# A change to a kernel

A Trainium2 kernel in raw Bass. Each change is traced through the code before it is run; then its result is given, and at the end why.

## The inputs

From the reference program:

~~~python
kernel_name = 'mk_seq_preln_d1_jaxref_r8_23dd58'
~~~

The reference program's inputs, by name, type and shape:

~~~text
L0_attn_hidden: float32 [8, 512, 128]
L0_attn_w_norm_in: float32 [128]
L0_attn_w_in_proj: float32 [128, 1544]
L0_attn_conv_w: float32 [256, 1, 4]
L0_attn_conv_b: float32 [256]
L0_attn_w_dt: float32 [8, 256]
L0_attn_b_dt: float32 [256]
L0_attn_A_log: float32 [8]
L0_attn_D: float32 [8]
L0_attn_w_norm_out: float32 [256]
L0_attn_w_out_proj: float32 [256, 128]
L0_ffn_gate_w: float32 [128, 4]
L0_ffn_gate_b: float32 [4]
L0_ffn_sw1: float32 [2, 128, 512]
L0_ffn_sb1: float32 [2, 512]
L0_ffn_sw2: float32 [2, 512, 128]
L0_ffn_sb2: float32 [2, 128]
L0_ffn_rw1: float32 [4, 128, 512]
L0_ffn_rb1: float32 [4, 512]
L0_ffn_rw2: float32 [4, 512, 128]
L0_ffn_rb2: float32 [4, 128]
~~~

## The kernel

This version passes the check below. Parts that the changes do not touch are left out, as marked.

~~~python
from contextlib import ExitStack
import numpy as np
import concourse.bass as bass
from concourse import mybir
ALU = mybir.AluOpType
ACT = mybir.ActivationFunctionType
AX_X = mybir.AxisListType.X
F32 = mybir.dt.float32
F32R = mybir.dt.float32r
BF16 = mybir.dt.bfloat16
P = 128
NCH = 4
SEQ = NCH * P
DI = 256
NB = DI // P
NH = 8
NP = NH // 2
HD = DI // NH
NS = 64
NG = 6
NE = 4
NF = 4
NBLK = NG * NF
TAPS = 4
RING = 3
LAG = 2
CHUNKS_FROM = 12
LATE = 4
LN_EPS = 1e-5
RMS_EPS = float(np.finfo(np.float32).eps)
CLAMP = 30.0
MASKED = -1e30
Z0, DT0, X0, B0, C0, WCOLS = 0, 256, 512, 768, 1280, 1792
def nth(s, per, k):
    if isinstance(s, int) and s * per + k <= 0:
        return None
    return s * per + k
def is_seq(s, n):
    return isinstance(s, int) and s == n
def build(nc, a, out):
# ... lines 41 to 43 left out
    with ExitStack() as ctx:
        def sb(name, shape, dt=F32):
            return ctx.enter_context(nc.sbuf_tensor(name, shape, dt))
        def sem(name):
            return ctx.enter_context(nc.semaphore(name))
        bank = [ctx.enter_context(nc.psum_tensor(f"bank{i}", [P, 512], F32)) for i in range(8)]
        HID = bank[0:2]
        FOUT = bank[2]
        TR = bank[3]
        MAIN = bank[4:8]
        TR_BF = TR[:, 0:256].bitcast(BF16)
        B2_BF = MAIN[2][:, 0:256].bitcast(BF16)
        ident = sb("ident", [P, P])
        ident_bf = sb("ident_bf", [P, P], BF16)
        ones = sb("ones", [P, P])
        upto = sb("upto", [P, P])
        mask = sb("mask", [P, NP, P], BF16)
        pick_head = sb("pick_head", [3 * NH, NH, P], BF16)
        minus_head = sb("minus_head", [3 * NH, NH, P], BF16)
        pick_expert = sb("pick_expert", [3 * NE, NE, P], BF16)
        lower = sb("lower", [P, NE, NE])
        carrier = sb("carrier", [P, RING + 1])
        half = sb("half", [P, 8])
        BT = sb("BT", [P, NP, SEQ])
        CT = sb("CT", [P, NP, SEQ])
# ... lines 69 to 96 left out
        wf_raw = late[:].rearrange("p (a n f) -> p a n f", a=2, n=NG)
        used = [0]
        def late_part(n):
            used[0] += n
            return late[:, used[0] - n:used[0]]
        w1h = sb("w1h", [P, NG, 512], F32R)
        w1l = sb("w1l", [P, NG, 512], F32R)
        w2h = sb("w2h", [P, NG, NF, P], F32R)
        w2l = sb("w2l", [P, NG, NF, P], F32R)
# ... lines 106 to 108 left out
        v1 = sb("v1", [P, 2, NCH])
        rs1 = sb("rs1", [P, 2, NCH])
# ... lines 111 to 116 left out
        xpad = sb("xpad", [P, NB, TAPS - 1 + SEQ])
# ... lines 118 to 135 left out
        state = sb("state", [P, NP, 2 * HD])
# ... lines 137 to 170 left out
        acc = late_part(SEQ)
        term = late_part(SEQ)
        out_t = late_part(NCH * P).rearrange("p (c d) -> p c d", c=NCH)
        def f(ap):
            return ap.bitcast(F32)
        rows_in, win_in, wdt_in, wf_in, small_in = (sem(n) for n in ("rows_in", "win_in", "wdt_in", "wf_in", "small_in"))
        zeros_set, consts_set, tables_set = sem("zeros_set"), sem("consts_set"), sem("tables_set")
        cols_psum, cols_set, w_scaled, wdtT_psum, wdtT_set = (sem(n) for n in ("cols_psum", "cols_set", "w_scaled", "wdtT_psum", "wdtT_set"))
        wdt_psum, wh_set, wl_set, weights_set, a_set, b2_set = (sem(n) for n in ("wdt_psum", "wh_set", "wl_set", "weights_set", "a_set", "b2_set"))
        fh_set = sem("fh_set")
        x_loaded = sem("x_loaded")
        ln1_stats = sem("ln1_stats")
        ln1_mv = sem("ln1_mv")
        ln1_v = sem("ln1_v")
        ln1_rs = sem("ln1_rs")
        hn_ready = sem("hn_ready")
        hnT_psum = sem("hnT_psum")
        hTh_ready = sem("hTh_ready")
        hTl_ready = sem("hTl_ready")
# ... lines 190 to 192 left out
        xpad_ready = sem("xpad_ready")
# ... lines 194 to 198 left out
        conv_step = sem("conv_step")
# ... lines 200 to 260 left out
        def bodies(eng, body):
            body(0, None, None)
            body(1, 0, None)
            body(2, 1, 0)
            with eng.Fori(3, n_seq - 1) as s:
                body(s, s - 1, s - 2)
            body(n_seq - 1, n_seq - 2, n_seq - 3)
            body(None, n_seq - 1, n_seq - 2)
            body(None, None, n_seq - 1)
        def block_at(i, prev, older):
            q, b = (older, NBLK - LATE + i) if i < LATE else (prev, i - LATE)
            return None if q is None or i < 0 else (q, b)
        def at(k):
            return slice(k * P, (k + 1) * P)
        @block.sync
        def _(sp_eng):
            src = [a["sb1"].rearrange("n (b p) -> (n b) p", p=P), a["rb1"].rearrange("n (b p) -> (n b) p", p=P),
                   a["sb2"], a["rb2"], a["conv_b"].rearrange("(b p) -> b p", p=P),
                   a["w_norm_in"].rearrange("(b p) -> b p", p=P), a["w_norm_out"].rearrange("(b p) -> b p", p=P)]
            sp_eng.dma_start(x_in[:], x_dram[0]).then_inc(x_loaded, 16)
            sp_eng.dma_start(w_raw, a["w_in_proj"]).then_inc(win_in, 16)
            r = 0
            for v in src:
                sp_eng.dma_start(rows[r:r + v.shape[0], :], v).then_inc(rows_in, 16)
                r += v.shape[0]
            sp_eng.dma_start(w_dt[:], a["w_dt"]).then_inc(wdt_in, 16)
            sp_eng.dma_start(b_dt[:], a["b_dt"].partition_broadcast(P)).then_inc(small_in, 16)
            sp_eng.dma_start(a_log[:], a["A_log"].partition_broadcast(P)).then_inc(small_in, 16)
            sp_eng.dma_start(d_bc[:], a["D"].partition_broadcast(P)).then_inc(small_in, 16)
            sp_eng.dma_start(gb[:], a["gate_b"].partition_broadcast(P)).then_inc(small_in, 16)
            sp_eng.dma_start(gw[:], a["gate_w"]).then_inc(small_in, 16)
            sp_eng.dma_start(conv_w[:], a["conv_w"].rearrange("(b p) one k -> p b (one k)", p=P)).then_inc(small_in, 16)
            sp_eng.dma_start(w_out_raw[:], a["w_out_proj"].rearrange("(b p) o -> p b o", p=P)).then_inc(small_in, 16)
            sp_eng.dma_start(wf_raw[:, 0, 0:2, :], a["sw1"].rearrange("n d f -> d n f")).then_inc(wf_in, 16)
            sp_eng.dma_start(wf_raw[:, 0, 2:6, :], a["rw1"].rearrange("n d f -> d n f")).then_inc(wf_in, 16)
            sp_eng.dma_start(wf_raw[:, 1, 0:2, :].rearrange("p n (b o) -> p n b o", o=P),
                             a["sw2"].rearrange("n (b p) o -> p n b o", p=P)).then_inc(wf_in, 16)
            sp_eng.dma_start(wf_raw[:, 1, 2:6, :].rearrange("p n (b o) -> p n b o", o=P),
                             a["rw2"].rearrange("n (b p) o -> p n b o", p=P)).then_inc(wf_in, 16)
            def body(s, prev, older):
                if s is not None and not is_seq(s, n_seq - 1):
                    sp_eng.wait_ge(xr_ready, nth(s, 4, 4))
                    sp_eng.dma_start(x_in[:], x_dram[s + 1]).then_inc(x_loaded, 16)
                if older is not None:
                    sp_eng.wait_ge(out_ready, nth(older, 1, 1))
                    sp_eng.dma_start(out_dram[older], out_t).then_inc(out_stored, 16)
            bodies(sp_eng, body)
            sp_eng.wait_ge(out_stored, 16 * n_seq)
        @block.tensor
        def _(pe):
            mm = nc.tensor.matmul
            def split(dst, stat_h, stat_l, mov_h, mov_l):
                mm(dst, stat_h, mov_l, start=True, stop=False)
                mm(dst, stat_l, mov_h, start=False, stop=False)
                return mm(dst, stat_h, mov_h, start=False, stop=True)
            def hn_transposes(s):
                if (v := nth(s, 4, -1)) is not None:
                    pe.wait_ge(yT_ready, v)
                for c in range(NCH):
                    pe.wait_ge(hn_ready, nth(s, 4, c + 1))
                    ins = nc.tensor.transpose(TR[:, at(c)], hn[:, c, :], ident[:])
                ins.then_inc(hnT_psum, 1)
            def proj(s, j):
# ... lines 324 to 337 left out
                if j >= 10:
                    dst = MAIN[j - 10]
                    last, k = ((b_ready, 3), (b_ready, 4), (xs_ready, 1), (xs_ready, 2))[j - 10]
                    pe.wait_ge(last, nth(s, 2 if last is xs_ready else 4, k))
                if j < 2:
                    ins = split(dst[:], wh[:, X0 + j * P:X0 + (j + 1) * P], wl[:, X0 + j * P:X0 + (j + 1) * P], hTh[:], hTl[:])
# ... lines 344 to 350 left out
            def x_tokens(s, i):
                pe.wait_ge(b_ready, nth(s, 4, i + 1))
                if i == 0:
                    pe.wait_ge(conv_step, nth(s, 8, 8))
                for j in range(2):
                    for b in range(NB):
                        ins = nc.tensor.transpose(MAIN[2 + i][:, at(2 * j + b)], cv[:, b, at(2 * i + j)], ident[:])
                ins.then_inc(xtok_psum, 1)
            def lcs(s, prev, older):
                if older is not None:
                    pe.wait_ge(out_ready, nth(older, 1, 1))
                elif prev is not None:
                    pe.wait_ge(gate_logits, nth(prev, 3, 1))
                pe.wait_ge(dt_steps, nth(s, 3, 3))
                mm(TR[:, 0:32], upto[:], dta[:], start=True, stop=True)
                mm(TR[:, 32:64], ones[:], dta[:], start=True, stop=True).then_inc(lcs_psum, 1)
            def l_transposes(s):
                pe.wait_ge(ecs_ready, nth(s, 3, 3))
                pe.wait_ge(lpart_steps, nth(s, 5, 5))
                for c in range(NCH):
                    ins = nc.tensor.transpose(TR_BF[0:3 * NH, at(c)], lparts[:, c, :, :].rearrange("p a h -> p (a h)"), ident_bf[:])
                ins.then_inc(lT_psum, 1)
            def segments(s, c):
                for hf in range(2):
# ... lines 375 to 378 left out
                    if c > 0 and hf == 0:
                        pe.wait_ge(y_steps, nth(s, 10, 1 if c == 1 else 3 * c - 3))
                    if c > 0 and hf == 1:
                        pe.wait_ge(state_step, nth(s, 8, (2, 5, 8)[c - 1]))
# ... lines 383 to 387 left out
            def b_tokens(s, c):
                if c == 0:
                    pe.wait_ge(lT_ready, nth(s, 1, 1))
                    pe.wait_ge(b_ready, nth(s, 4, 4))
                if c > 1:
                    pe.wait_ge(yT_ready, nth(s, 4, c - 1))
                for n in range(NP):
                    ins = nc.tensor.transpose(TR[:, at(n)], BT[:, n, at(c)], ident[:])
                ins.then_inc(btok_psum, 1)
# ... lines 397 to 429 left out
            def y_transposes(s, c):
                if c < NCH - 2:
                    pe.wait_ge(btok_ready, nth(s, 3, c + 2))
                elif c < NCH - 1 or is_seq(s, n_seq - 1):
                    pe.wait_ge(yT_ready, nth(s, 4, c))
                else:
                    pe.wait_ge(hTl_ready, nth(s + 1, 1, 1))
                pe.wait_ge(yz_ready, nth(s, 4, c + 1))
                for b in range(NB):
                    ins = nc.tensor.transpose(TR[:, at(b)], yz[:, at(b)], ident[:])
                ins.then_inc(yT_psum, 1)
            def out_projection(s):
                pe.wait_ge(mg_ready, nth(s, 8, 8))
                pe.wait_ge(yT_ready, nth(s, 4, 4))
                for c in range(NCH):
                    for b in range(NB):
                        ins = mm(MAIN[2][:, at(c)], yT[:, b, at(c)], w_out[:, b, :], start=(b == 0), stop=(b == NB - 1))
                ins.then_inc(o_psum, 1)
            def f_transposes(s, prev):
                pe.wait_ge(yT_ready, nth(prev, 4, 4))
                for c in range(NCH):
                    pe.wait_ge(fn_ready, nth(prev, 4, c + 1))
                    ins = nc.tensor.transpose(TR[:, at(c)], fn[:, c, :], ident[:])
                ins.then_inc(fT_psum, 1)
            def gate(prev):
                pe.wait_ge(fTl_ready, nth(prev, 1, 1))
                for c in range(NCH):
                    ins = split(TR[:, c * NE:(c + 1) * NE], fTh[:, at(c)], fTl[:, at(c)], gwh[:], gwl[:])
                ins.then_inc(gate_psum, 1)
            def g_transposes(s, prev):
                if s is not None:
                    pe.wait_ge(c2_ready, nth(s, 2, 1))
                pe.wait_ge(gate_steps, nth(prev, 13, 13))
                for c in range(NCH):
                    ins = nc.tensor.transpose(B2_BF[0:3 * NE, at(c)], gparts[:, c, :, :].rearrange("p a h -> p (a h)"), ident_bf[:])
                ins.then_inc(gT_psum, 1)
            def weight_rows(s, prev, e):
                if e == 0:
                    pe.wait_ge(gT_ready, nth(prev, 1, 1))
                if e == 0 and s is not None:
                    pe.wait_ge(c2_ready, nth(s, 2, 2))
                if e >= 2:
                    pe.wait_ge(wbc_ready, nth(prev, 4, e - 1))
                mm(MAIN[3 - e % 2][:], pick_expert[:, e, :], gT[:], start=True, stop=True).then_inc(wbc_psum, 1)
            def first(prev, b):
                if is_seq(prev, 0) and b == 0:
                    pe.wait_ge(fh_set, 4)
                g, k = divmod(b, NF)
                if (v := nth(prev, NBLK, b - 1)) is not None:
                    pe.wait_ge(act_ready, v)
                if b == 0:
                    pe.wait_ge(fTl_ready, nth(prev, 1, 1))
                split(HID[b % 2][:], w1h[:, g, at(k)], w1l[:, g, at(k)], fTh[:], fTl[:]).then_inc(hid_psum, 1)
            def second(prev, b):
                g, k = divmod(b, NF)
                begins = b in (0, 8, 12, 16, 20)
# ... lines 486 to 496 left out
                mm(FOUT[:], w2l[:, g, k, :], act_h[:, r, :], start=False, stop=False)
                mm(FOUT[:], w2h[:, g, k, :], act_h[:, r, :], start=False, stop=ends).then_inc(second_done, 1)
            def out_transposes(prev, older):
                if prev is not None:
                    pe.wait_ge(gate_logits, nth(prev, 3, 1))
                else:
                    pe.wait_ge(fTl_ready, nth(older, 1, 1))
                pe.wait_ge(acc_ready, nth(older, 4, 4))
                for c in range(NCH):
                    ins = nc.tensor.transpose(TR[:, at(c)], acc[:, at(c)], ident[:])
                ins.then_inc(outT_psum, 1)
            def scan_part(s, prev, older, i):
                if i == 0:
                    proj(s, 0)
                    proj(s, 1)
                if i == 2:
                    proj(s, 2)
                    proj(s, 3)
                if i == 3:
                    proj(s, 4)
                if i == 4:
                    proj(s, 5)
                    proj(s, 6)
                    proj(s, 7)
                if i in (5, 6):
                    proj(s, i + 3)
                    x_tokens(s, i - 5)
                if i == 7:
                    proj(s, 10)
                    proj(s, 11)
                if i in (8, 9):
                    proj(s, i + 4)
                if i == 9:
                    lcs(s, prev, older)
                if i == 10:
                    l_transposes(s)
                if i >= CHUNKS_FROM:
                    c, step = divmod(i - CHUNKS_FROM, 3)
                    if step == 0:
                        segments(s, c)
                        if c < NCH - 1:
                            b_tokens(s, c)
                    if step == 1:
                        if c > 0:
                            y_transposes(s, c - 1)
                        gram(s, c, prev)
                    if step == 2:
                        if c == NCH - 1 and not is_seq(s, n_seq - 1):
                            hn_transposes(s + 1)
                        y_product(s, c)
            def body(s, prev, older):
# ... lines 548 to 575 left out
                if s is not None:
                    out_projection(s)
            pe.wait_ge(tables_set, 1)
            pe.wait_ge(rows_in, 7 * 16)
            nc.tensor.transpose(MAIN[0][:, 0:35], rows[:], ident[0:35, 0:35]).then_inc(cols_psum, 1)
            hn_transposes(0)
            pe.wait_ge(w_scaled, 1)
            nc.tensor.transpose(MAIN[1][0:NH, 0:P], w_raw[:, 1536:1544], ident[:]).then_inc(wdtT_psum, 1)
            pe.wait_ge(wdtT_set, 1)
            pe.wait_ge(wdt_in, 16)
            mm(MAIN[2][:, 0:DI], wdtT[:], w_dt[:], start=True, stop=True).then_inc(wdt_psum, 1)
            bodies(pe, body)
        @block.scalar
        def _(act):
            nc.scalar.preload_act_table_set("natural_log_exp_and_others")
            def hT(s):
                act.wait_ge(hnT_psum, nth(s, 1, 1))
                nc.scalar.copy(hTh[:], TR[:]).then_inc(hTh_ready, 1)
            def x_copy(s, b):
                act.wait_ge(proj_psum, nth(s, 14, b + 1))
                nc.scalar.copy(xpad[:, b, TAPS - 1:], MAIN[b][:]).then_inc(xpad_ready, 1)
            def fT(prev):
                act.wait_ge(fT_psum, nth(prev, 1, 1))
                nc.scalar.copy(fTh[:], TR[:]).then_inc(fTh_ready, 1)
            def silu_z(s, c):
                act.wait_ge(proj_psum, nth(s, 14, c + 3))
                nc.scalar.activation(sz[:, c, :], MAIN[(c + 2) % 4][:, 0:DI], ACT.Silu).then_inc(sz_ready, 1)
            def b_copy(s, b):
                act.wait_ge(proj_psum, nth(s, 14, b + 7))
                nc.scalar.copy(BT[:, b, :], MAIN[(b + 2) % 4][:]).then_inc(b_ready, 1)
            def c_copy(s, b):
                act.wait_ge(proj_psum, nth(s, 14, b + 11))
                nc.scalar.copy(CT[:, b, :], MAIN[b][:]).then_inc(c2_ready, 1)
            def silu_x(s, i):
                act.wait_ge(xtok_psum, nth(s, 2, i + 1))
                nc.scalar.activation(xs[:, 2 * i:2 * i + 2, :].rearrange("p c d -> p (c d)"), MAIN[2 + i][:], ACT.Silu)\
                    .then_inc(xs_ready, 1)
            def softplus(s):
                act.wait_ge(dt_clamped, nth(s, 1, 1))
                nc.scalar.activation(sp[:], sp[:], ACT.Exp).then_inc(dt_exp, 1)
                act.wait_ge(dt_exp, nth(s, 1, 1))
                nc.scalar.activation(sp[:], sp[:], ACT.Ln, bias=1.0).then_inc(dt_log, 1)
            def gate_exps(prev):
                act.wait_ge(gate_logits, nth(prev, 3, 3))
                nc.scalar.activation(gexp[:], lg[:], ACT.Exp).then_inc(gate_exp, 1)
            def chunk_decays(s):
                act.wait_ge(lcs_psum, nth(s, 1, 1))
                nc.scalar.activation(ecs[:].rearrange("p c h -> p (c h)"), TR[:, 0:32], ACT.Exp).then_inc(ecs_ready, 1)
                tot = TR[:, 32:64].rearrange("p (c n t) -> p c n t", n=NP, t=2)
                for t in range(2):
                    q = slice(64 * t, 64 * t + 64)
                    nc.scalar.activation(tdx[q, :, :], tot[q, :, :, t], ACT.Exp).then_inc(ecs_ready, 1)
            def weight_copy(prev, e):
                act.wait_ge(wbc_psum, nth(prev, 4, e + 1))
                nc.scalar.copy(wbc[:, e, :], MAIN[3 - e % 2][:]).then_inc(wbc_ready, 1)
            def relu(prev, b):
                act.wait_ge(hid_psum, nth(prev, NBLK, b + 1))
                if (v := nth(prev, NBLK, b + 1 - RING)) is not None:
                    act.wait_ge(second_done, v)
                nc.scalar.activation(act_h[:, b % RING, :], HID[b % 2][:], ACT.Relu, bias=b1[:, b:b + 1])\
                    .then_inc(act_h_ready, 1)
                nc.scalar.activation(act_f[:, b % RING, :], HID[b % 2][:], ACT.Relu, bias=b1[:, b:b + 1])\
                    .then_inc(act_ready, 1)
            def keep_x1(prev, older):
                if older is not None:
                    act.wait_ge(out_ready, nth(older, 1, 1))
                act.wait_ge(x1_ready, nth(prev, 4, 4))
                nc.scalar.copy(x1_kept[:], x1).then_inc(x1_kept_ready, 1)
            def shared_out(prev):
                act.wait_ge(second_done, nth(prev, NBLK, 8))
                if (v := nth(prev, 1, 0)) is not None:
                    act.wait_ge(outT_psum, v)
                nc.scalar.activation(acc, FOUT[:], ACT.Identity, bias=b2sum[:], scale=0.5).then_inc(shared_ready, 1)
            def decays(s, c):
                for hf in range(2):
                    act.wait_ge(seg_psum, nth(s, 8, 2 * c + hf + 1))
                    if hf == 0 and (v := nth(s, 8, 2 * c)) is not None:
                        act.wait_ge(mg_ready, v)
                    if c > 0 and hf == 0:
                        act.wait_ge(xw_ready, nth(s, 6, 2 * c))
                    nc.scalar.activation(decay[:, hf, :, :].rearrange("p n l -> p (n l)"), MAIN[hf][:], ACT.Exp)\
                        .then_inc(decay_ready, 1)
                if c < NCH - 1:
                    act.wait_ge(btok_psum, nth(s, 3, c + 1))
                    nc.scalar.copy(btok[:], TR[:]).then_inc(btok_ready, 1)
            def y_out(s, c):
                act.wait_ge(yz_ready, nth(s, 4, c + 1))
                nc.scalar.activation(junk[:], yz[:], ACT.Square, accum_out=ssq[:, c:c + 1]).then_inc(ssq_ready, 1)
                act.wait_ge(yT_psum, nth(s, 4, c + 1))
                nc.scalar.copy(yT[:, :, at(c)], TR[:, 0:DI].rearrange("p (b t) -> p b t", t=P)).then_inc(yT_ready, 1)
            def scan_part(s, i):
                if i == 0:
                    x_copy(s, 0)
                    x_copy(s, 1)
                if i == 2:
                    nc.scalar.preload_act_table_set("silu_and_others")
                    silu_z(s, 0)
                    silu_z(s, 1)
                if i in (3, 4):
                    silu_z(s, i - 1)
                if i == 4:
                    b_copy(s, 0)
                    b_copy(s, 1)
                if i in (5, 6):
                    b_copy(s, i - 3)
                    silu_x(s, i - 5)
                if i in (8, 9):
                    c_copy(s, i - 6)
                if i == 9:
                    chunk_decays(s)
                if i >= CHUNKS_FROM:
                    c, step = divmod(i - CHUNKS_FROM, 3)
                    if step == 0:
                        decays(s, c)
                    if step == 1 and c > 0:
                        y_out(s, c - 1)
                    if step == 2 and c == NCH - 1 and not is_seq(s, n_seq - 1):
                        hT(s + 1)
            def body(s, prev, older):
                for i in range(NBLK):
                    if prev is not None and i == 4:
                        fT(prev)
                    if prev is not None and i in (11, 12):
                        weight_copy(prev, 2 * i - 22)
                        weight_copy(prev, 2 * i - 21)
                    if s is not None:
                        scan_part(s, i)
                    if prev is not None and i == 9:
                        keep_x1(prev, older)
                    if new := block_at(i, prev, older):
                        relu(*new)
                    if s is not None and i == 6:
                        nc.scalar.preload_act_table_set("natural_log_exp_and_others")
                    if prev is not None and i == 6:
                        gate_exps(prev)
                    if s is not None and i == 6:
                        softplus(s)
# ... lines 713 to 716 left out
            act.wait_ge(cols_psum, 1)
            nc.scalar.copy(cols[:], MAIN[0][:, 0:35]).then_inc(cols_set, 1)
            hT(0)
            act.wait_ge(wdtT_psum, 1)
            nc.scalar.copy(wdtT[:], MAIN[1][0:NH, 0:P]).then_inc(wdtT_set, 1)
            act.wait_ge(cols_set, 1)
            nc.scalar.activation(b2sh[:], b2s[:, 0:1], ACT.Identity, bias=b2s[:, 1:2]).then_inc(b2_set, 1)
# ... lines 724 to 730 left out
        def _(dve):
            v_ = nc.vector
            def split_small():
                dve.wait_ge(a_set, 1)
                v_.tensor_scalar(a_neg[:], a_exp[:], -1.0 / HD, None, ALU.mult).then_inc(a_set, 1)
                v_.tensor_copy(gwh[:], gw[:]).then_inc(a_set, 1)
                dve.wait_ge(a_set, 3)
                v_.tensor_tensor(gwl[:], gw[:], f(gwh[:]), ALU.subtract).then_inc(a_set, 1)
                for b in range(NB):
                    v_.tensor_scalar(w_out[:, b, :], w_out_raw[:, b, :], wn_out[:, b:b + 1], None, ALU.mult).then_inc(a_set, 1)
                dve.wait_ge(a_set, 6)
            def split_ffn():
                dve.wait_ge(wf_in, 4 * 16)
                v_.tensor_copy(w1h[:], wf_raw[:, 0]).then_inc(fh_set, 1)
                v_.tensor_copy(w2h[:].rearrange("p n b o -> p (n b o)"), wf_raw[:, 1].rearrange("p n f -> p (n f)")).then_inc(fh_set, 1)
                dve.wait_ge(fh_set, 2)
                v_.tensor_tensor(w1l[:], wf_raw[:, 0], f(w1h[:]), ALU.subtract).then_inc(fh_set, 1)
                v_.tensor_tensor(w2l[:].rearrange("p n b o -> p (n b o)"), wf_raw[:, 1].rearrange("p n f -> p (n f)"),
                                 f(w2h[:].rearrange("p n b o -> p (n b o)")), ALU.subtract).then_inc(fh_set, 1)
            def norm1(s):
                dve.wait_ge(x_loaded, nth(s, 16, 16))
                for c in range(NCH):
                    v_.bn_stats(st1[:, c, :], x_in[:, c, :]).then_inc(ln1_stats, 1)
                dve.wait_ge(ln1_stats, nth(s, 4, 4))
                v_.memset(carrier[:, RING:RING + 1], 0.0)
                for c in range(NCH):
                    v_.bn_aggr(mv1[:, c, :], st1[:, c, :]).then_inc(ln1_mv, 1)
                dve.wait_ge(ln1_mv, nth(s, 4, 4))
                v_.tensor_scalar(v1[:, 0, :], mv1[:, :, 1], LN_EPS, None, ALU.add).then_inc(ln1_v, 1)
                v_.tensor_scalar(v1[:, 1, :], mv1[:, :, 1], 1.0 + RMS_EPS, LN_EPS * RMS_EPS, ALU.mult, ALU.add).then_inc(ln1_v, 1)
            def norm1_apply(s):
                dve.wait_ge(ln1_rs, nth(s, 1, 1))
                if (v := nth(s, 1, 0)) is not None:
                    dve.wait_ge(hnT_psum, v)
                for c in range(NCH):
                    v_.tensor_scalar(hn[:, c, :], x_in[:, c, :], mv1[:, c, 0:1], rs1[:, 1, c:c + 1], ALU.subtract, ALU.mult)\
                        .then_inc(hn_ready, 1)
            def residual(s):
                v_.tensor_scalar(one_rs[:], rs1[:, 0, :], 1.0, None, ALU.add).then_inc(xr_scales, 1)
                v_.tensor_tensor(mean_rs[:], mv1[:, :, 0], rs1[:, 0, :], ALU.mult).then_inc(xr_scales, 1)
                dve.wait_ge(xr_scales, nth(s, 2, 2))
                for c in range(NCH):
                    v_.tensor_scalar(xr[:, c, :], x_in[:, c, :], one_rs[:, c:c + 1], mean_rs[:, c:c + 1], ALU.mult, ALU.subtract)\
                        .then_inc(xr_ready, 1)
            def hT_low(s):
                dve.wait_ge(hTh_ready, nth(s, 1, 1))
                v_.tensor_tensor(hTl[:], TR[:], f(hTh[:]), ALU.subtract).then_inc(hTl_ready, 1)
            def conv(s, b):
                dve.wait_ge(xpad_ready, nth(s, 2, b + 1))
                v_.tensor_scalar(cv[:, b, :], xpad[:, b, 0:SEQ], conv_w[:, b, 0:1], conv_b[:, b:b + 1], ALU.mult, ALU.add)\
                    .then_inc(conv_step, 1)
                for k in range(1, TAPS):
                    dve.wait_ge(conv_step, nth(s, 8, 4 * b + k))
                    v_.scalar_tensor_tensor(cv[:, b, :], xpad[:, b, k:k + SEQ], conv_w[:, b, k:k + 1], cv[:, b, :],
                                            ALU.mult, ALU.add).then_inc(conv_step, 1)
            def dt_add(s, c):
                dve.wait_ge(sz_ready, nth(s, 4, c + 1))
                v_.tensor_tensor(dtv[:, c, :], MAIN[(c + 2) % 4][:, DI:2 * DI], b_dt[:], ALU.add).then_inc(dtv_ready, 1)
            def dt_clamp(s):
                dve.wait_ge(dtv_ready, nth(s, 4, 4))
                v_.tensor_scalar(sp[:], dtv[:], CLAMP, None, ALU.min).then_inc(dt_clamped, 1)
            def dt_decay(s):
                dve.wait_ge(dt_log, nth(s, 1, 1))
                v_.tensor_tensor(dtv[:], dtv[:], sp[:], ALU.max).then_inc(dt_steps, 1)
                dve.wait_ge(dt_steps, nth(s, 3, 1))
                v_.tensor_reduce(dsum[:], dtv[:].rearrange("p c (h d) -> p (c h) d", d=HD), AX_X, ALU.add).then_inc(dt_steps, 1)
                dve.wait_ge(dt_steps, nth(s, 3, 2))
                v_.tensor_tensor(dta[:].rearrange("p (c h) -> p c h", h=NH), dsum[:].rearrange("p (c h) -> p c h", h=NH),
                                 a_neg[:].unsqueeze(1).to_broadcast([P, NCH, NH]), ALU.mult).then_inc(dt_steps, 1)
            def three_parts(src, parts, r1, r2, steps, s, per, first):
                v_.tensor_copy(parts[:, :, 0, :], src).then_inc(steps, 1)
                dve.wait_ge(steps, nth(s, per, first + 1))
                v_.tensor_tensor(r1[:], src, parts[:, :, 0, :], ALU.subtract).then_inc(steps, 1)
                dve.wait_ge(steps, nth(s, per, first + 2))
                v_.tensor_copy(parts[:, :, 1, :], r1[:]).then_inc(steps, 1)
                dve.wait_ge(steps, nth(s, per, first + 3))
                v_.tensor_tensor(r2[:], r1[:], parts[:, :, 1, :], ALU.subtract).then_inc(steps, 1)
                dve.wait_ge(steps, nth(s, per, first + 4))
                v_.tensor_copy(parts[:, :, 2, :], r2[:]).then_inc(steps, 1)
            def l_parts(s):
                dve.wait_ge(ecs_ready, nth(s, 3, 3))
                three_parts(TR[:, 0:32].rearrange("p (c h) -> p c h", h=NH), lparts, rem1, rem2, lpart_steps, s, 5, 0)
            def lT_copy(s):
                dve.wait_ge(lT_psum, nth(s, 1, 1))
                v_.tensor_copy(lT[:], TR_BF[0:3 * NH, :]).then_inc(lT_ready, 1)
            def c_copy(s, b):
                dve.wait_ge(proj_psum, nth(s, 14, b + 11))
                v_.tensor_copy(CT[:, b, :], MAIN[b][:]).then_inc(c_ready, 1)
            def attend(s, c, step):
# ... lines 820 to 827 left out
                if step == 2:
# ... lines 829 to 847 left out
                    if c < NCH - 1:
# ... lines 849 to 858 left out
                        for t in range(2):
                            q, d = slice(64 * t, 64 * t + 64), slice(HD * t, HD * t + HD)
                            if c == 0:
                                v_.tensor_copy(state[q, :, d], own[q, :, d]).then_inc(state_step, 1)
                            else:
                                v_.tensor_tensor(state[q, :, d], own[q, :, d], state_m[q, :, d], ALU.add).then_inc(state_step, 1)
                        dve.wait_ge(state_step, nth(s, 8, first + 2))
            def mean_square(s):
                dve.wait_ge(ssq_ready, nth(s, 4, 4))
                v_.tensor_scalar(msq[:], ssq[:], 1.0 / DI, RMS_EPS, ALU.mult, ALU.add).then_inc(msq_ready, 1)
            def add_residual(prev):
                dve.wait_ge(o_psum, nth(prev, 1, 1))
                dve.wait_ge(rstd_ready, nth(prev, 1, 1))
                if (v := nth(prev, 1, 0)) is not None:
                    dve.wait_ge(x1_kept_ready, v)
                for c in range(NCH):
                    v_.scalar_tensor_tensor(x1[:, c, :], MAIN[2][:, at(c)], rstd[:, c:c + 1], xr[:, c, :], ALU.mult, ALU.add)\
                        .then_inc(x1_ready, 1)
            def norm2(prev):
                dve.wait_ge(x1_ready, nth(prev, 4, 4))
                for c in range(NCH):
                    v_.bn_stats(st2[:, c, :], x1[:, c, :]).then_inc(ln2_stats, 1)
                dve.wait_ge(ln2_stats, nth(prev, 4, 4))
                v_.memset(carrier[:, RING:RING + 1], 0.0)
                for c in range(NCH):
                    v_.bn_aggr(mv2[:, c, :], st2[:, c, :]).then_inc(ln2_mv, 1)
                dve.wait_ge(ln2_mv, nth(prev, 4, 4))
                v_.tensor_scalar(v2[:], mv2[:, :, 1], LN_EPS, None, ALU.add).then_inc(ln2_v, 1)
            def norm2_apply(prev):
                dve.wait_ge(ln2_rs, nth(prev, 1, 1))
                for c in range(NCH):
                    v_.tensor_scalar(fn[:, c, :], x1[:, c, :], mv2[:, c, 0:1], rs2[:, c:c + 1], ALU.subtract, ALU.mult)\
                        .then_inc(fn_ready, 1)
            def fT_low(prev):
                dve.wait_ge(fTh_ready, nth(prev, 1, 1))
                v_.tensor_tensor(fTl[:], TR[:], f(fTh[:]), ALU.subtract).then_inc(fTl_ready, 1)
            def logits(prev):
                dve.wait_ge(gate_psum, nth(prev, 1, 1))
                v_.tensor_tensor(lg[:], TR[:, 0:NCH * NE].rearrange("p (c e) -> p c e", e=NE),
                                 gb[:].unsqueeze(1).to_broadcast([P, NCH, NE]), ALU.add).then_inc(gate_logits, 1)
                dve.wait_ge(gate_logits, nth(prev, 3, 1))
                v_.tensor_reduce(gmax[:], lg[:], AX_X, ALU.max).then_inc(gate_logits, 1)
                dve.wait_ge(gate_logits, nth(prev, 3, 2))
                v_.tensor_tensor(lg[:], lg[:], gmax[:].unsqueeze(2).to_broadcast([P, NCH, NE]), ALU.subtract).then_inc(gate_logits, 1)
            def top_two(prev):
                def step(k):
                    dve.wait_ge(gate_steps, nth(prev, 13, k))
# ... lines 906 to 929 left out
            def gT_copy(prev):
                dve.wait_ge(gT_psum, nth(prev, 1, 1))
                v_.tensor_copy(gT[:], B2_BF[0:3 * NE, :]).then_inc(gT_ready, 1)
            def act_low(prev, b):
                r = b % RING
                dve.wait_ge(act_ready, nth(prev, NBLK, b + 1))
                v_.tensor_tensor(act_l[:, r, :], act_f[:, r, :], f(act_h[:, r, :]), ALU.subtract).then_inc(act_l_ready, 1)
            def routed_out(prev, e):
                dve.wait_ge(second_done, nth(prev, NBLK, 12 + 4 * e))
                dve.wait_ge(wbc_ready, nth(prev, 4, 4))
                if (v := nth(prev, 4, e)) is not None:
                    dve.wait_ge(acc_ready, v)
                v_.scalar_tensor_tensor(term, FOUT[:], b2r[:, e:e + 1], wbc[:, e, :], ALU.add, ALU.mult).then_inc(term_ready, 1)
            def store(prev):
                dve.wait_ge(x1_kept_ready, nth(prev, 1, 1))
                dve.wait_ge(outT_psum, nth(prev, 1, 1))
                if (v := nth(prev, 16, 0)) is not None:
                    dve.wait_ge(out_stored, v)
                v_.tensor_tensor(out_t.rearrange("p c d -> p (c d)"), TR[:], x1_kept[:].rearrange("p c d -> p (c d)"), ALU.add)\
                    .then_inc(out_ready, 1)
            def scan_part(s, i):
                last = is_seq(s, n_seq - 1)
                if i == 1:
                    conv(s, 0)
                if i == 2:
                    dt_add(s, 0)
                    dt_add(s, 1)
                if i == 3:
                    dt_add(s, 2)
                if i == 4:
                    dt_add(s, 3)
                    dt_clamp(s)
                if i == 7:
                    c_copy(s, 0)
                    c_copy(s, 1)
                if i == 8:
                    dt_decay(s)
                if i == 9:
                    l_parts(s)
                if i == 10:
                    lT_copy(s)
                    residual(s)
                if i >= CHUNKS_FROM:
                    attend(s, *divmod(i - CHUNKS_FROM, 3))
                if i == 15 and not last:
                    norm1(s + 1)
                if i == 18 and not last:
                    norm1_apply(s + 1)
            def body(s, prev, older):
                for i in range(NBLK):
# ... lines 980 to 986 left out
                    if prev is not None:
                        if i == 0:
                            add_residual(prev)
                            norm2(prev)
                        if i == 5:
                            logits(prev)
                        if i == 7:
                            top_two(prev)
                        if i == 10:
                            gT_copy(prev)
                    if is_seq(s, 0) and i == 3:
                        split_small()
                    if is_seq(s, 0) and i == 10:
                        split_ffn()
                    if older is not None and i == 7:
                        store(older)
                    if new := block_at(i, prev, older):
                        act_low(*new)
                    if s is not None:
                        if i == 2:
                            conv(s, 1)
                        if i == NBLK - 1 and not is_seq(s, n_seq - 1):
                            hT_low(s + 1)
                    if older is not None and i == 3 + LAG:
# ... lines 1011 to 1024 left out
            dve.wait_ge(wh_set, 1)
            v_.tensor_tensor(wl[:, X0:], w_raw[:, 256:1536], f(wh[:, X0:]), ALU.subtract).then_inc(weights_set, 1)
            hT_low(0)
            v_.tensor_copy(wh[:, 0:256], w_raw[:, 0:256]).then_inc(wh_set, 1)
            dve.wait_ge(wdt_psum, 1)
            v_.tensor_copy(wh[:, DT0:DT0 + DI], MAIN[2][:, 0:DI]).then_inc(wh_set, 1)
            dve.wait_ge(wh_set, 3)
            v_.tensor_tensor(wl[:, 0:256], w_raw[:, 0:256], f(wh[:, 0:256]), ALU.subtract).then_inc(wl_set, 1)
            dve.wait_ge(wl_set, 1)
            v_.tensor_tensor(wl[:, DT0:DT0 + DI], MAIN[2][:, 0:DI], f(wh[:, DT0:DT0 + DI]), ALU.subtract).then_inc(weights_set, 1)
            bodies(dve, body)
        @block.gpsimd
        def _(pool):
            g = nc.gpsimd
            for t, v in ((ident, 0.0), (ident_bf, 0.0), (ones, 1.0), (upto, 1.0), (mask, 0.0), (pick_head, 0.0),
                         (minus_head, 0.0), (pick_expert, 0.0), (lower, 1.0), (half, -0.5), (state, 0.0)):
                g.memset(t[:], v).then_inc(zeros_set, 1)
            g.memset(xpad[:, :, 0:TAPS - 1], 0.0).then_inc(zeros_set, 1)
            pool.wait_ge(zeros_set, 12)
            g.affine_select(out=ident[:], in_=ident[:], pattern=[[-1, P]], compare_op=ALU.not_equal, fill=1.0, base=0,
                            channel_multiplier=1).then_inc(tables_set, 1)
            g.affine_select(out=ident_bf[:], in_=ident_bf[:], pattern=[[-1, P]], compare_op=ALU.not_equal, fill=1.0, base=0,
                            channel_multiplier=1).then_inc(tables_set, 1)
            g.affine_select(out=upto[:], in_=upto[:], pattern=[[1, P]], compare_op=ALU.is_ge, fill=0.0, base=0,
                            channel_multiplier=-1).then_inc(tables_set, 1)
            g.affine_select(out=mask[:], in_=mask[:], pattern=[[0, NP], [1, P]], compare_op=ALU.is_ge, fill=MASKED, base=0,
                            channel_multiplier=-1).then_inc(tables_set, 1)
            g.affine_select(out=lower[:], in_=lower[:], pattern=[[1, NE], [-1, NE]], compare_op=ALU.is_gt, fill=0.0, base=0,
                            channel_multiplier=0).then_inc(tables_set, 1)
            k = 5
            for t, n, v in ((pick_head, NH, 1.0), (minus_head, NH, -1.0), (pick_expert, NE, 1.0)):
                for part in range(3):
                    g.affine_select(out=t[:], in_=t[:], pattern=[[-1, n], [0, P]], compare_op=ALU.not_equal, fill=v,
                                    base=-part * n, channel_multiplier=1).then_inc(tables_set, 1)
                    k += 1
                    pool.wait_ge(tables_set, k)
            def rsqrt1(s):
                pool.wait_ge(ln1_v, nth(s, 2, 2))
                g.tensor_tensor(rs1[:].rearrange("p a c -> p (a c)"), v1[:].rearrange("p a c -> p (a c)"), half[:], ALU.pow)\
                    .then_inc(ln1_rs, 1)
            def rsqrt2(prev):
                pool.wait_ge(ln2_v, nth(prev, 1, 1))
                g.tensor_tensor(rs2[:], v2[:], half[:, 0:NCH], ALU.pow).then_inc(ln2_rs, 1)
            def rsqrt_y(s):
                pool.wait_ge(msq_ready, nth(s, 1, 1))
                g.tensor_tensor(rstd[:], msq[:], half[:, 0:NCH], ALU.pow).then_inc(rstd_ready, 1)
            def skip(s, c):
                if c == 0:
                    pool.wait_ge(xs_ready, nth(s, 2, 2))
                if (v := nth(s, 4, c)) is not None:
                    pool.wait_ge(yz_ready, v)
                g.tensor_tensor(xd[:].rearrange("p (h d) -> p h d", h=NH), xs[:, c, :].rearrange("p (h d) -> p h d", h=NH),
                                d_bc[:].unsqueeze(2).to_broadcast([P, NH, HD]), ALU.mult).then_inc(xd_ready, 1)
            def weigh(s, c):
                for hf in range(2):
                    pool.wait_ge(decay_ready, nth(s, 8, 2 * c + hf + 1))
                    if hf == 0 and (v := nth(s, 3, c)) is not None:
                        pool.wait_ge(s_psum, v)
                    g.tensor_tensor(xw[:, :, hf, :], xs[:, c, :].rearrange("p (n t d) -> p n t d", n=NP, t=2)[:, :, hf, :],
                                    decay[:, hf, :, P - 1:P].to_broadcast([P, NP, HD]), ALU.mult).then_inc(xw_ready, 1)
            def add_term(prev, e):
                pool.wait_ge(term_ready, nth(prev, 4, e + 1))
                if e == 0:
                    pool.wait_ge(shared_ready, nth(prev, 1, 1))
                else:
                    pool.wait_ge(acc_ready, nth(prev, 4, e))
                g.tensor_tensor(acc, acc, term, ALU.add).then_inc(acc_ready, 1)
            def body(s, prev, older):
                last = is_seq(s, n_seq - 1)
                if prev is not None:
                    rsqrt2(prev)
                if older is not None:
                    add_term(older, 3)
                for i in range(CHUNKS_FROM, NBLK):
                    c, step = divmod(i - CHUNKS_FROM, 3)
                    if s is not None and step == 0:
                        skip(s, c)
                        if c < NCH - 1:
                            weigh(s, c)
                    if s is not None and i == 16 and not last:
                        rsqrt1(s + 1)
                    if prev is not None and i in (15 + LAG, 19 + LAG):
                        add_term(prev, (i - 15 - LAG) // 4)
                if prev is not None:
                    add_term(prev, 2)
                if s is not None:
                    rsqrt_y(s)
            rsqrt1(0)
            bodies(pool, body)
_INS = ["hidden", "w_norm_in", "w_in_proj", "conv_w", "conv_b", "w_dt", "b_dt", "A_log", "D", "w_norm_out", "w_out_proj"]
_FFN = ["gate_w", "gate_b", "sw1", "sb1", "sw2", "sb2", "rw1", "rb1", "rw2", "rb2"]
def kernel(**inputs):
    import concourse.bacc as _bacc
    from concourse import mybir as _mybir
    from concourse.bass_utils import run_bass_kernel_spmd as _run
    nc = _bacc.Bacc("TRN2", target_bir_lowering=False, num_devices=1)
    arrays, args = {}, {}
    for name in ["L0_attn_" + n for n in _INS] + ["L0_ffn_" + n for n in _FFN]:
        v = np.ascontiguousarray(inputs[name])
        arrays[name + "_dram"] = v
        args[name.split("_", 2)[2]] = nc.dram_tensor(name + "_dram", v.shape, _mybir.dt.from_np(v.dtype), kind="ExternalInput").ap()
    out = nc.dram_tensor("out_dram", inputs["L0_attn_hidden"].shape, _mybir.dt.float32, kind="ExternalOutput").ap()
# ... lines 1127 to 1130 left out
~~~

## The check

Each version is built for the chip and then run in the instruction-level simulator with its race detector on. The run must end, and the outputs must be finite and agree with the reference within bounds. A version can fail by a data race, a semaphore race, a deadlock, NaN or inf, wrong values, a read of memory that it has not written, or a refusal by the build. The simulator fills memory that was never written with NaN and refuses most reads of bytes that still belong to an earlier tile.

## Change 1, to the kernel above

~~~diff
--- before.py
+++ after.py
@@ -177,7 +177,7 @@
         zeros_set, consts_set, tables_set = sem("zeros_set"), sem("consts_set"), sem("tables_set")
         cols_psum, cols_set, w_scaled, wdtT_psum, wdtT_set = (sem(n) for n in ("cols_psum", "cols_set", "w_scaled", "wdtT_psum", "wdtT_set"))
         wdt_psum, wh_set, wl_set, weights_set, a_set, b2_set = (sem(n) for n in ("wdt_psum", "wh_set", "wl_set", "weights_set", "a_set", "b2_set"))
-        fh_set = sem("fh_set")
+        fh_set, fl_set = sem("fh_set"), sem("fl_set")
         x_loaded = sem("x_loaded")
         ln1_stats = sem("ln1_stats")
         ln1_mv = sem("ln1_mv")
@@ -473,7 +473,7 @@
                 mm(MAIN[3 - e % 2][:], pick_expert[:, e, :], gT[:], start=True, stop=True).then_inc(wbc_psum, 1)
             def first(prev, b):
                 if is_seq(prev, 0) and b == 0:
-                    pe.wait_ge(fh_set, 4)
+                    pe.wait_ge(fl_set, 2)
                 g, k = divmod(b, NF)
                 if (v := nth(prev, NBLK, b - 1)) is not None:
                     pe.wait_ge(act_ready, v)
@@ -588,6 +588,13 @@
         @block.scalar
         def _(act):
             nc.scalar.preload_act_table_set("natural_log_exp_and_others")
+            def ffn_high(k):
+                if k == 0:
+                    act.wait_ge(wf_in, 4 * 16)
+                    nc.scalar.copy(w1h[:], wf_raw[:, 0]).then_inc(fh_set, 1)
+                else:
+                    nc.scalar.copy(w2h[:].rearrange("p n b o -> p (n b o)"), wf_raw[:, 1].rearrange("p n f -> p (n f)"))\
+                        .then_inc(fh_set, 1)
             def hT(s):
                 act.wait_ge(hnT_psum, nth(s, 1, 1))
                 nc.scalar.copy(hTh[:], TR[:]).then_inc(hTh_ready, 1)
@@ -682,6 +689,8 @@
                 if i in (8, 9):
                     c_copy(s, i - 6)
                 if i == 9:
+                    if is_seq(s, 0):
+                        ffn_high(0)
                     chunk_decays(s)
                 if i >= CHUNKS_FROM:
                     c, step = divmod(i - CHUNKS_FROM, 3)
@@ -700,6 +709,8 @@
                         weight_copy(prev, 2 * i - 21)
                     if s is not None:
                         scan_part(s, i)
+                    if is_seq(s, 0) and i == 14:
+                        ffn_high(1)
                     if prev is not None and i == 9:
                         keep_x1(prev, older)
                     if new := block_at(i, prev, older):
@@ -739,14 +750,6 @@
                 for b in range(NB):
                     v_.tensor_scalar(w_out[:, b, :], w_out_raw[:, b, :], wn_out[:, b:b + 1], None, ALU.mult).then_inc(a_set, 1)
                 dve.wait_ge(a_set, 6)
-            def split_ffn():
-                dve.wait_ge(wf_in, 4 * 16)
-                v_.tensor_copy(w1h[:], wf_raw[:, 0]).then_inc(fh_set, 1)
-                v_.tensor_copy(w2h[:].rearrange("p n b o -> p (n b o)"), wf_raw[:, 1].rearrange("p n f -> p (n f)")).then_inc(fh_set, 1)
-                dve.wait_ge(fh_set, 2)
-                v_.tensor_tensor(w1l[:], wf_raw[:, 0], f(w1h[:]), ALU.subtract).then_inc(fh_set, 1)
-                v_.tensor_tensor(w2l[:].rearrange("p n b o -> p (n b o)"), wf_raw[:, 1].rearrange("p n f -> p (n f)"),
-                                 f(w2h[:].rearrange("p n b o -> p (n b o)")), ALU.subtract).then_inc(fh_set, 1)
             def norm1(s):
                 dve.wait_ge(x_loaded, nth(s, 16, 16))
                 for c in range(NCH):
@@ -867,6 +870,8 @@
                 dve.wait_ge(ssq_ready, nth(s, 4, 4))
                 v_.tensor_scalar(msq[:], ssq[:], 1.0 / DI, RMS_EPS, ALU.mult, ALU.add).then_inc(msq_ready, 1)
             def add_residual(prev):
+                if is_seq(prev, 0):
+                    dve.wait_ge(fl_set, 2)
                 dve.wait_ge(o_psum, nth(prev, 1, 1))
                 dve.wait_ge(rstd_ready, nth(prev, 1, 1))
                 if (v := nth(prev, 1, 0)) is not None:
@@ -996,8 +1001,6 @@
                             gT_copy(prev)
                     if is_seq(s, 0) and i == 3:
                         split_small()
-                    if is_seq(s, 0) and i == 10:
-                        split_ffn()
                     if older is not None and i == 7:
                         store(older)
                     if new := block_at(i, prev, older):
@@ -1036,13 +1039,28 @@
         @block.gpsimd
         def _(pool):
             g = nc.gpsimd
-            for t, v in ((ident, 0.0), (ident_bf, 0.0), (ones, 1.0), (upto, 1.0), (mask, 0.0), (pick_head, 0.0),
-                         (minus_head, 0.0), (pick_expert, 0.0), (lower, 1.0), (half, -0.5), (state, 0.0)):
+            def ffn_low(k):
+                pool.wait_ge(fh_set, k + 1)
+                if k == 0:
+                    g.tensor_tensor(w1l[:], wf_raw[:, 0], f(w1h[:]), ALU.subtract).then_inc(fl_set, 1)
+                else:
+                    g.tensor_tensor(w2l[:].rearrange("p n b o -> p (n b o)"), wf_raw[:, 1].rearrange("p n f -> p (n f)"),
+                                    f(w2h[:].rearrange("p n b o -> p (n b o)")), ALU.subtract).then_inc(fl_set, 1)
+            def rsqrt1(s):
+                pool.wait_ge(ln1_v, nth(s, 2, 2))
+                g.tensor_tensor(rs1[:].rearrange("p a c -> p (a c)"), v1[:].rearrange("p a c -> p (a c)"), half[:], ALU.pow)\
+                    .then_inc(ln1_rs, 1)
+            for t, v in ((ident, 0.0), (half, -0.5)):
+                g.memset(t[:], v).then_inc(zeros_set, 1)
+            pool.wait_ge(zeros_set, 2)
+            g.affine_select(out=ident[:], in_=ident[:], pattern=[[-1, P]], compare_op=ALU.not_equal, fill=1.0, base=0,
+                            channel_multiplier=1).then_inc(tables_set, 1)
+            rsqrt1(0)
+            for t, v in ((ident_bf, 0.0), (ones, 1.0), (upto, 1.0), (mask, 0.0), (pick_head, 0.0),
+                         (minus_head, 0.0), (pick_expert, 0.0), (lower, 1.0), (state, 0.0)):
                 g.memset(t[:], v).then_inc(zeros_set, 1)
             g.memset(xpad[:, :, 0:TAPS - 1], 0.0).then_inc(zeros_set, 1)
             pool.wait_ge(zeros_set, 12)
-            g.affine_select(out=ident[:], in_=ident[:], pattern=[[-1, P]], compare_op=ALU.not_equal, fill=1.0, base=0,
-                            channel_multiplier=1).then_inc(tables_set, 1)
             g.affine_select(out=ident_bf[:], in_=ident_bf[:], pattern=[[-1, P]], compare_op=ALU.not_equal, fill=1.0, base=0,
                             channel_multiplier=1).then_inc(tables_set, 1)
             g.affine_select(out=upto[:], in_=upto[:], pattern=[[1, P]], compare_op=ALU.is_ge, fill=0.0, base=0,
@@ -1058,10 +1076,6 @@
                                     base=-part * n, channel_multiplier=1).then_inc(tables_set, 1)
                     k += 1
                     pool.wait_ge(tables_set, k)
-            def rsqrt1(s):
-                pool.wait_ge(ln1_v, nth(s, 2, 2))
-                g.tensor_tensor(rs1[:].rearrange("p a c -> p (a c)"), v1[:].rearrange("p a c -> p (a c)"), half[:], ALU.pow)\
-                    .then_inc(ln1_rs, 1)
             def rsqrt2(prev):
                 pool.wait_ge(ln2_v, nth(prev, 1, 1))
                 g.tensor_tensor(rs2[:], v2[:], half[:, 0:NCH], ALU.pow).then_inc(ln2_rs, 1)
@@ -1095,8 +1109,12 @@
                     rsqrt2(prev)
                 if older is not None:
                     add_term(older, 3)
+                if is_seq(s, 0):
+                    ffn_low(0)
                 for i in range(CHUNKS_FROM, NBLK):
                     c, step = divmod(i - CHUNKS_FROM, 3)
+                    if is_seq(s, 0) and i == CHUNKS_FROM + 4:
+                        ffn_low(1)
                     if s is not None and step == 0:
                         skip(s, c)
                         if c < NCH - 1:
@@ -1109,7 +1127,6 @@
                     add_term(prev, 2)
                 if s is not None:
                     rsqrt_y(s)
-            rsqrt1(0)
             bodies(pool, body)
 _INS = ["hidden", "w_norm_in", "w_in_proj", "conv_w", "conv_b", "w_dt", "b_dt", "A_log", "D", "w_norm_out", "w_out_proj"]
 _FFN = ["gate_w", "gate_b", "sw1", "sb1", "sw2", "sb2", "rw1", "rb1", "rw2", "rb2"]
~~~

### Trace

1. The diff, hunk by hunk.
   - Adds semaphore `fl_set`.
   - PE `first(0, 0)` waits `fl_set` 2 instead of `fh_set` 4.
   - ACT gains `ffn_high(k)`, copying `wf_raw` into `w1h` and `w2h`, with `fh_set` +1 each.
   - ACT calls it at i=9 before `chunk_decays`, and at i=14 after `scan_part`.
   - DVE loses `split_ffn`. `add_residual(0)` gains a wait on `fl_set` 2, and the call at i=10 goes.
   - Pool gains `ffn_low(k)`, writing `w1l` and `w2l`.
   - Pool setup becomes `ident` and `half`, a wait on `zeros_set` 2, the ident select, `rsqrt1(0)`, then the other memsets and selects.
   - Pool calls `ffn_low(0)` before the chunk loop and `ffn_low(1)` at i=16. The late `rsqrt1(0)` is removed.

2. Setup counts. `ident` and `half` give `zeros_set` 2. The second list has nine entries, giving 11, and the `xpad` memset gives 12, so `pool.wait_ge(zeros_set, 12)` is met. `tables_set` is 1 after ident, then `ident_bf`, `upto`, `mask` and `lower` reach 5. Nine more selects reach 14, matching `k = 5` counted up nine times. PE's wait for 1 still means ident. `half` is covered by `zeros_set` 2 before `rsqrt1(0)` reads it.

3. Do the new FFN operands fit their engines? `wf_raw[:, 0]` is [128, 6, 512], as is `w1h`. The flattened `w2h` is [128, 3072], as is the flattened source. ACT already writes F32R in `nc.scalar.copy(hTh[:], TR[:])`. Pool's two inputs and its output are all in SBUF, so its ban on PSUM is not met. The Trainium skill states no rule against Pool producing this dtype. DVE and Pool may contend for the shared port pair, which costs time only. No tensor is added.

4. Are the FFN values ordered? ACT waits `wf_in` 64, the full count of four DMAs. The copies raise `fh_set` to 1 and 2, both on ACT, whose queue is strict FIFO. `ffn_low(0)` needs 1 and reads `w1h`; `ffn_low(1)` needs 2 and reads `w2h`. The Pool outputs raise `fl_set` to 1 and 2, and PE waits for 2 before `w1h` or `w1l`. `second` reads `w2h` and `w2l` later on the same PE stream. This closes.

5. `wf_raw` is a view of `late`, 2·6·512 = 6144 floats per partition. Can anyone overwrite it while ACT or Pool still reads? Printed parts are `acc`, `term` and `out_t`, 512 each; other parts are left out. `x1` is used bare, like them, and its first write is `add_residual(0)`, now behind `fl_set` 2. `acc` follows `second_done` 8, hence `first`. `term` and `out_t` are later DVE work. The likely users `fn`, `act_f` and `wbc` come after DVE's or PE's `fl_set` wait as well. ACT's own reads are covered, since Pool's result follows `fh_set`. No overlap is found in print.

6. Can body 0 stall? ACT's `ffn_high(0)` at i=9 waits only for `wf_in`, and SP issues those DMAs with no preceding wait. Pool `ffn_low(0)` needs ACT i=9. At i=15 Pool runs `weigh(0, 1)`, needing `decay_ready` 3, from ACT at i=15 after `ffn_high(1)` at i=14. `ffn_low(1)` then finds `fh_set` 2. `rsqrt1(1)` follows at i=16, and DVE needs its `ln1_rs` 2 at i=18. Nothing before ACT i=14 waits on `ffn_low(1)`. No cycle.

7. Can early `rsqrt1(0)` deadlock? It needs `ln1_v` 2 from `norm1(0)`, which needs `x_loaded` 16, SP's first DMA. The DVE prelude before it is left out; the printed code shows no wait on later Pool work there. No cycle can be shown.

8. What did the old place of `rsqrt1(0)` order besides `rs1`? Formerly Pool passed `zeros_set` 12 and `tables_set` 14 before `rsqrt1(0)` raised `ln1_rs` to 1. DVE's `dve.wait_ge(ln1_rs, nth(s, 1, 1))` in `norm1_apply(0)` therefore came after every memset and table. `hn_ready` carried that to PE, `hnT_psum` to ACT. Now `ln1_rs` 1 proves only `half`, `ident` and `rs1`.

9. Which readers leaned on that chain?
   - `conv(0, 0)` at i=1 reads `xpad[:, b, 0:SEQ]`, whose columns 0 to 2 come only from Pool's `memset(xpad[:, :, 0:TAPS - 1], 0.0)`. Its printed wait is `xpad_ready` 1, from ACT `x_copy`, which writes columns 3 onward after `proj_psum`.
   - `lcs(0)` at i=9 reads `upto` and `ones` after `dt_steps` 3.
   - `l_transposes(0)` at i=10 reads `ident_bf` after `ecs_ready` and `lpart_steps`.

   None of these waits has a Pool source later than ident.

10. Could another Pool increment restore the order before conv? After `rsqrt1(0)`, Pool's next ones are `zeros_set` 3 to 12 and `tables_set` 2 to 14. The printed waiters on those are Pool itself and PE at `tables_set` 1. `fl_set` and `xd_ready` come only in body 0, and `fl_set` is first awaited by others in body(1, 0). So in print, Pool's `xpad` memset and DVE's conv read have nothing between them. In time the memset very probably lands first, since projection must run before conv, but that gap is not an ordering and the race detector tests the ordering.

11. Left-out lines in `body` (DVE and PE), the DVE prelude, `proj` and `segments` could hold a wait on `zeros_set` 12 or `tables_set` 14. They are not guessed at. The early PE wait for only 1 fits a code that waits explicitly just where the `ln1_rs` chain did not yet reach.

12. Weighing. The FFN split across ACT and Pool closes on `fh_set`, `fl_set` and the new `add_residual` wait. Setup counts agree and no cycle appears. What remains is the order lost by moving `rsqrt1(0)` ahead of the memsets and tables. The first printed victim is conv's read of the `xpad` columns, then `upto` and `ones` in `lcs`. Unless an unprinted wait covers them, a data race is reported; values would probably still be right. The forecast is a data race, with real doubt from the omitted lines.

Verdict before the run: it fails with a data race (chance of passing: 42 in 100).

### Result

The version failed with a data race.

~~~text
RaceCondition: Single-core race (core 0)
READ(xpad) without proper synchronization with prior op WRITE(xpad) which is Pool instruction #19, but this READ is only synchronized with Pool instructions through #9.
Prior Instruction I-5904 :  PL Memset out=[dt.float32@xpad_set:[[1030, 128], [515, 2], [1, 3]]] mode=Const constant=0  update:S[zeros_set]++1
Current Instruction I-4225 : DVE TensorScalarPtr wait:S[xpad_ready]>=1 out=[dt.float32@cv_set:[[1024, 128], [1, 512]]] in=[dt.float32@xpad_set:[[1030, 128], [1, 512]], dt.float32@conv_w_set:[[8, 128], [1, 1]], dt.float32@cols_set+30:[[35, 128], [1, 1]]] op0=AluOpType.mult reverse0=False op1=AluOpType.add reverse1=False apply_transpose=False is_tensor_scalar_addr=False is_scalar_tensor_tensor=False is_tensor_tensor_scan=False negate_second_output=False  update:S[conv_step]++1
~~~

## Trying a fix

Steps 8 to 10 found it: DVE's `conv(0, 0)` read is covered only through Pool #9, while the `xpad` memset is #19. A repair needs `tables_set` 14 before `bodies(pe, body)`; `proj_psum` carries it onward, also serving step 9's `upto`, `ones` and `ident_bf`.

~~~diff
--- before.py
+++ after.py
@@ -585,4 +585,5 @@
             pe.wait_ge(wdt_in, 16)
             mm(MAIN[2][:, 0:DI], wdtT[:], w_dt[:], start=True, stop=True).then_inc(wdt_psum, 1)
+            pe.wait_ge(tables_set, 14)
             bodies(pe, body)
         @block.scalar
~~~

Count 14 is one ident select, four more and nine in the loop, all behind `zeros_set` 12. PE then covers its own table reads, and `proj_psum` and `xpad_ready` carry the order to ACT and DVE. Pool's setup waits only on itself and on `ln1_v`, which PE's bodies do not feed, so no cycle appears. The doubt is a left-out reader outside that chain, or an unprinted use of `late` overlapping the moved FFN reads. A pass is likelier. Chance of passing: 79 in 100.

The patched version passed the check.

The pass confirms that no race is reported with the wait in PE's stream, and no deadlock. The patch cures the fault but adds more order than needed: the `xpad` read requires `zeros_set` 12, and `lcs(0)` is the first printed reader, after the prelude, of a table set after ident. It gives up overlap of the first projections with Pool's table building. "all behind `zeros_set` 12" is false: ident's select follows `zeros_set` 2. The patched version was not run on a chip.

## Why change 1 failed

The rule, from the message: the read must be synchronized with the Pool instruction that wrote the bytes. In the passing kernel, Pool passed `zeros_set` 12 and `tables_set` 14 before `rsqrt1(0)`, so every wait that followed from `ln1_rs` also covered the memsets and tables.

On a chip the engines run independently, so stale columns are possible, but several Pool memsets compete with the projection chain, and the outcome there is not run.

The trace in hindsight. The forecast was right by the right cause. Steps 8 to 10 decided it, naming the exact pair in the message.

Step 9 is false in "None of these waits has a Pool source later than ident": `rsqrt1(0)` follows ident's select, and its pow reaches DVE through `ln1_rs`.

Step 5's "likely users" of `late`, step 10's "very probably lands first" and step 11's reading of the PE wait are guesses. Steps 7 and 11 rested on left-out lines; the result settles that none of them orders the xpad memset before conv. The second suspicion, `upto` and `ones` in `lcs`, was not tested by the message; the patched version guards it by PE's wait for `tables_set` 14 before its bodies. The trace did not look at `state`, whose memset Pool completes before that count is reached. The FFN split is kept by the patched version.

To carry over. When an instruction whose increment others wait on is moved ahead of setup writes on its queue, list every buffer written between its new place and its old one and find, for each later access to those bytes from another engine, a wait, direct or through other engines, that still covers that write.
